# A change to a kernel

A Trainium2 kernel in raw Bass for eight cores. Each change is traced through the code before it is run; then its result is given, and at the end why.

## The inputs

From the reference program:

~~~python
kernel_name = 'mk_xattn_seq_d4_seqx_r8_9e0278'
~~~

The reference program's inputs, by name, type and shape, before any split over the cores:

~~~text
x: float32 [4, 512, 128]
ctx_1024: float32 [4, 154, 128]
L0_xattn_w_qkv: float32 [128, 384]
L0_xattn_b_qkv: float32 [384]
L0_xattn_w_ckv: float32 [128, 256]
L0_xattn_b_ckv: float32 [256]
L0_xattn_g1: float32 [128]
L0_xattn_be1: float32 [128]
L0_xattn_g2: float32 [128]
L0_xattn_be2: float32 [128]
L0_xattn_gf: float32 [128]
L0_xattn_bf: float32 [128]
L0_xattn_w1: float32 [128, 512]
L0_xattn_b1: float32 [512]
L0_xattn_w2: float32 [512, 128]
L0_xattn_b2: float32 [128]
L1_xattn_Wq1: float32 [128, 128]
L1_xattn_Wkv1: float32 [128, 256]
L1_xattn_Wo1: float32 [128, 128]
L1_xattn_bo1: float32 [128]
L1_xattn_Wq2: float32 [128, 128]
L1_xattn_Wkv2: float32 [128, 256]
L1_xattn_Wo2: float32 [128, 128]
L1_xattn_bo2: float32 [128]
L1_xattn_Wff1: float32 [128, 1024]
L1_xattn_bff1: float32 [1024]
L1_xattn_Wff2: float32 [512, 128]
L1_xattn_bff2: float32 [128]
L1_xattn_ln1_s: float32 [128]
L1_xattn_ln1_b: float32 [128]
L1_xattn_ln2_s: float32 [128]
L1_xattn_ln2_b: float32 [128]
L1_xattn_ln3_s: float32 [128]
L1_xattn_ln3_b: float32 [128]
L2_xattn_wq_m: float32 [128, 128]
L2_xattn_bq_m: float32 [128]
L2_xattn_wk_m: float32 [128, 128]
L2_xattn_bk_m: float32 [128]
L2_xattn_wv_m: float32 [128, 128]
L2_xattn_bv_m: float32 [128]
L2_xattn_g_m: float32 [128]
L2_xattn_b_m: float32 [128]
L2_xattn_wq_c: float32 [128, 128]
L2_xattn_bq_c: float32 [128]
L2_xattn_wk_c: float32 [128, 128]
L2_xattn_bk_c: float32 [128]
L2_xattn_wv_c: float32 [128, 128]
L2_xattn_bv_c: float32 [128]
L2_xattn_g_c: float32 [128]
L2_xattn_b_c: float32 [128]
L2_xattn_f0_w: float32 [128, 128]
L2_xattn_f0_b: float32 [128]
L2_xattn_f1_w: float32 [128, 128]
L2_xattn_f1_b: float32 [128]
L2_xattn_g_d: float32 [128]
L2_xattn_b_d: float32 [128]
L3_xattn_Wq: float32 [128, 128]
L3_xattn_Wk: float32 [128, 128]
L3_xattn_Wv: float32 [128, 128]
~~~

## The kernel

This version passes the check below. Parts that the changes do not touch are left out, as marked.

~~~python
from contextlib import ExitStack
import concourse.bass as bass
from concourse import mybir
F32 = mybir.dt.float32
BF16 = mybir.dt.bfloat16
ALU = mybir.AluOpType
ACT = mybir.ActivationFunctionType
AX = mybir.AxisListType
CORES = 8
P = 128
B, T, D = 4, 512, 128
SHARE = CORES // B
HALVES = 2
HT = T // HALVES
TPH = HT // P
NT = T // P
OT = T // SHARE // P
S = 154
SB = S - P
KB = 32
H, DH = 16, 8
PAIRS = H // 2
GROUPS = H // 4
TERMS = 6
KR = TERMS * DH
# ... lines 26 to 29 left out
ONES = 1.0019378662109375
FC = 4
EPS = 1e-5
# ... lines 33 to 39 stand in the diff
STACKED = 16 * 2
SLOTS = 6
OPERANDS = ([("k", a, h) for a in (CAUSAL, SELF) for h in range(HALVES)]
            + [("q", a, h) for a in (CAUSAL, SELF, CROSS) for h in range(HALVES)] + [("kc", l) for l in range(2)])
RAW_LEFT = [OPERANDS.index(key) for key in (("k", CAUSAL, 0), ("q", CAUSAL, 0), ("kc", 0))]
# ... lines 45 to 74 left out
SET_COLUMNS = [sum(n for _, n in s) for s in WEIGHT_SETS]
WEIGHT_AT = {}
for _set, _names in enumerate(WEIGHT_SETS):
    _at = 0
    for _name, _n in _names:
# ... lines 80 to 91 stand in the diff
        return [(j, t, "both") for j in range(4) for t in range(TPH)]
# ... lines 93 to 104 stand in the diff
        return 0
    return max(0, kt - TPH * hf) * P
def diagonal(c, kt):
    a, hf, _ = round_of(c)
    return a == CAUSAL and kt not in ("A", "B") and kt >= TPH * hf
ENGINES = ("PE", "ACT", "DVE", "POOL", "SP")
SLACK = 0.15
MODE_SWITCH = 0.1
TABLE_LOAD = 1.28
FILLER = 0.11
# ... lines 115 to 121 stand in the diff
def small_tiles(job):
    return job[0] in ("PV", "nm", "vc", "sel") or job[0] == "ST" and job[2] == "B"
AHEAD = {
}
# ... lines 126 to 132 stand in the diff
SEM_HOP = 0.07
PE_LATENCY = 0.15
DMA_TIME = 2.8
def plan():
    jobs = {}
    def mm(n, count=1, fp32=True):
        return ("PE", count * (0.005 + n / (592 if fp32 else 2390)))
    def act(n, count=1, columns=0):
        return ("ACT", count * (0.14 + 0.095 * columns + n / 1215))
    def dve(n, count=1):
        return ("DVE", count * (0.1 + n / 960))
# ... lines 144 to 147 left out
    def add(job, bank, stages, deps, lag=0.0):
        merged = []
        for engine, cost in stages:
            if merged and merged[-1][0] == engine:
                cost += merged.pop()[1]
            merged.append((engine, cost))
        jobs[job] = (bank, merged, [d for d in deps if d], lag)
    def norm(k, t, src, affine=True):
# ... lines 156 to 186 left out
    for key, time, after in ((("k", CAUSAL, 1), 0.9, ("sel", "kc", 0, 0)), (("k", SELF, 0), 0.9, ("nm", 0)), (("kc", 1), 0.6, ("nm", 0))):
# ... lines 188 to 193 left out
    for hf in range(HALVES):
# ... lines 195 to 201 left out
        for what in "qk":
            split((what, CAUSAL, hf), HT, turned + [("load", "w0")])
        add(("v", CAUSAL, hf), "R", [mm(P, 2), dve(HT)], turned + [("load", "bc0"), ("v_ones",),
                                                                   None if hf else ("sel", "k", CAUSAL, 0, 0)])
    add(("ctxT",), "R", [mm(P, 1.05), act(S)], [("load", "ctx")])
    split(("kc", 0), S, [("ctxT",), ("load", "w1"), ("col",)])
    add(("vc", 0), "R", [mm(D, 5), dve(P, 5)], [("ctxT",), ("load", "w1"), ("load", "bc0"), ("v_ones",),
                                                ("sel", "kc", 0, 0)])
# ... lines 210 to 216 stand in the diff
            norm(2, t, ("hat", 1, t), False)
            add(("bias", "b2", t), None, [pool(P)], [("hat", 2, t)])
            add(("turn", 2, t), "R", [mm(P, 0.55), act(P, 1, 2)], [("hat", 2, t)])
            add(("hid", t), "R", [mm(FC * P, 1, False), mm(P, 4), act(FC * P)], [("turn", 2, t), ("split",)])
            add(("ffn", 0, t), "R", [mm(D, 4), dve(P)], [("hid", t), ("bias", "b2", t)])
# ... lines 222 to 225 left out
        split(("k", SELF, hf), HT, turned)
# ... lines 227 to 242 left out
            add(("gate", t), "AB", [mm(2 * P, 2, False), mm(P, 4), act(2 * P, 2), dve(2 * P, 2), dve_sb(FC * P), ("DVE", SEM_HOP)],
                [("turn", 5, t), ("lin", t)])
# ... lines 245 to 283 left out
    steps = [(c, kt) for c in range(ROUNDS) for kt in key_tiles(c)]
    for c in range(ROUNDS):
        a, hf, g = round_of(c)
# ... lines 287 to 289 left out
        if a == CAUSAL:
            ready.append(("mask",))
            ready += [there("k", a, h) for h in range(hf + 1)] + [there("kc", 0)]
        elif a == CROSS:
            ready += [there("kc", 1)]
        units = []
        for u in max_units(c):
            key = ("S", c, *u)
# ... lines 298 to 308 stand in the diff
            n = HT - first_query(c, kt)
            columns = n if kt == "B" else 4 * n
            add(("ST", c, kt), "AB", [mm(n, 1 if kt == "B" else 4, False), act(columns)], [("nm", c), before,
                ("PV", *steps[steps.index((c, kt)) - SLOTS]) if steps.index((c, kt)) >= SLOTS else None])
            before = ("ST", c, kt)
            if diagonal(c, kt):
# ... lines 315 to 325 stand in the diff
            followers[d].append(j)
    rank = {}
    def way(j):
        if (j, 0) not in rank:
            _, stages, _, lag = jobs[j]
            rest = lag + max((way(f) for f in followers[j]), default=0.0)
            for i in reversed(range(len(stages))):
                rest += stages[i][1] + SEM_HOP
# ... lines 334 to 343 left out
    for job in jobs:
# ... lines 345 to 347 left out
    waiting = {j: len(set(d)) for j, (_, _, d, _) in jobs.items()}
    ready = {(j, 0): 0.0 for j in jobs if not waiting[j]}
    tiled, table = False, "exp"
    while ready:
# ... lines 352 to 365 left out
                               - STAY * (o[1] == "PE" and small_tiles(o[2]) != tiled)
# ... lines 367 to 381 left out
        order[e].append(j)
        now = clock[e] + SEM_HOP + (PE_LATENCY if e == "PE" else 0.0)
        if e == "PE" and bank:
# ... lines 385 to 388 left out
            continue
        done[j] = now + lag
        if j[0] == "acc":
# ... lines 392 to 398 stand in the diff
    assert len(done) == len(jobs), "jobs that wait for one another"
    return {e: order[e] for e in ENGINES}, banks, done, busy, fillers
def four_cross_attention_blocks(nc: bass.Bass, out: bass.AP, x_in, ctx_in, mask_in, rows_in, bc_in, weights_in):
    ORDER, BANK_OF, _, _, FILLERS = plan()
    nth = {}
    for engine in ENGINES:
        seen = {}
        for job in ORDER[engine]:
            seen[job[0]] = seen.get(job[0], 0) + 1
            nth[(engine, job)] = seen[job[0]]
    with ExitStack() as ctx:
        def sb(name, shape, dt=F32):
            return ctx.enter_context(nc.sbuf_tensor(name, shape, dt))
        def sem(name):
            return ctx.enter_context(nc.semaphore(name))
        x = sb("x", [P, NT, D])
        tm = sb("tm", [P, NT, D])
# ... lines 416 to 439 left out
        v_self = sb("v_self", [P, 2, NT, H, DH + 1])
        vc_a = sb("vc_a", [P, 2, H, DH + 1])
        vc_b = sb("vc_b", [P, 2, GROUPS, DH + 1])
        E = sb("E", [P, SLOTS, 4, HT])
        raw = sb("raw", [P, 12, HT])
        parts = sb("parts", [P, 12, 3, HT], BF16)
        hid0 = sb("hid0", [P, HALVES, FC, HT])
# ... lines 447 to 453 stand in the diff
        ve = sb("ve", [P, NT])
# ... lines 455 to 461 stand in the diff
        vd = sb("vd", [P, NT, D])
        qd = sb("qd", [P, OT * P])
        kx = {a: sb("kx_" + a, [P, S]) for a in "cd"}
# ... lines 465 to 468 left out
        late = sb("late", [P, 2, OT * T])
        probs = late[:, 0].rearrange("p (t k) -> p t k", t=OT)
        probs_t = late[:, 1].rearrange("p (t k n) -> p t k n", t=OT, k=NT)
# ... lines 472 to 499 left out
        def half(buf, hf):
# ... lines 501 to 518 left out
        x_loaded = [sem(f"x_loaded{i}") for i in range(HALVES)]
# ... lines 520 to 539 left out
        op_no = {key: i for i, key in enumerate(OPERANDS)}
# ... lines 541 to 545 left out
        max_joined = sem("max_joined")
        nm_step = sem("nm_step")
        nm_ready = sem("nm_ready")
# ... lines 549 to 554 stand in the diff
        var_eps = sem("var_eps")
        rstd_ready = sem("rstd_ready")
        scaled = sem("scaled")
# ... lines 558 to 569 left out
        for job in ORDER["PE"]:
# ... lines 571 to 578 left out
        def await_bank(eng, key):
            u, n = turn[key]
            eng.wait_ge(filled[u], n)
            return bank(u)
        def fills(key):
            return filled[turn[key][0]]
        def frees(key):
            return freed[turn[key][0]]
        def await_taken(eng, key):
            u, n = turn[key]
            eng.wait_ge(freed[u], n)
        def await_hat(eng, k, t):
            eng.wait_ge(hat_ready, nth[("DVE", ("hat", k, t))])
        def await_biased(eng, key, t):
            eng.wait_ge(x_biased, nth[("POOL", ("bias", key, t))])
# ... lines 594 to 607 left out
        def await_slot(eng, c, kt):
# ... lines 609 to 612 left out
            if k == key_tiles(r)[-1]:
                await_bank(eng, ("acc", r))
# ... lines 615 to 633 left out
        def pe_turn(pe, job):
            _, k, t = job
            if k in (0, 2, 3, 4, 5, 8, 9, 10):
# ... lines 637 to 643 stand in the diff
            ps = claim(pe, job)
            pe.transpose(ps[:, 0:P], src[:, t, :], ident[:, :]).then_inc(fills(job), 1)
        def pe_project(pe, job):
            what, a, hf = job
            k, *at = PROJ[a]
            name, o = at["qkv".index(what)]
# ... lines 650 to 690 left out
        def pe_scores_for_max(pe, job):
            _, c, j, i, what = job
            a, hf, g = round_of(c)
            h = 4 * g + j
            q = q_stack[0:STACK, HALVES * a + hf, h, :]
            k = k_stack[0:STACK, min(a, 1), h // 2, :]
            await_operand(pe, ("q", a, hf), g)
            if a != CROSS and what != "ctx":
                for b in ([i] if what == "half" else range(hf + 1) if a == CAUSAL else range(HALVES)):
# ... lines 700 to 705 stand in the diff
            ps = claim(pe, job)
            if what == "ctx":
                for t in range(TPH):
                    mm = pe.matmul(ps[:, t * S:(t + 1) * S], q[:, t * P:(t + 1) * P], kc,
                                   start=True, stop=True)
            elif what == "half":
                for t in range(TPH):
# ... lines 713 to 723 left out
        def pe_turn_max(pe, job):
            c = job[1]
            pe.wait_ge(nm_ready, nth[("POOL", job)])
# ... lines 727 to 735 left out
        def pe_shifted_scores(pe, job):
# ... lines 737 to 739 left out
            await_taken(pe, ("nm", c))
            ps = claim(pe, job)
            q0 = first_query(c, kt)
            for j in range(4):
# ... lines 744 to 749 left out
                k = kc_stack[0:STACK, l, h // 2, 0:P] if kt == "A" else k_stack[0:STACK, a, h // 2, kt * P:(kt + 1) * P]
                mm = pe.matmul(ps[:, j * HT:j * HT + HT - q0], k, q, start=True, stop=True)
            mm.then_inc(fills(job), 1)
        def pe_weighted_values(pe, job):
            _, c, kt = job
            a, hf, g = round_of(c)
            l = min(a, 1)
            e = slot(c, kt)
            first, last = kt == key_tiles(c)[0], kt == key_tiles(c)[-1]
# ... lines 759 to 765 stand in the diff
            await_taken(pe, ("ST", c, kt))
            if diagonal(c, kt):
                pe.wait_ge(cut_done, nth[("DVE", ("cut", c, kt))])
            ps = bank("ACC")
            q0 = first_query(c, kt)
            for j in range(4):
                h = 4 * g + j
                o = ps[KB * j:KB * j + DH + 1, q0:HT]
                if kt == "B":
# ... lines 775 to 805 left out
        def pe_ffn_out(pe, job):
            _, l, t = job
            w = pe_weight(pe, "L1_xattn_Wff2" if l else "L0_xattn_w2")
            if l:
                pe.wait_ge(hidden_ready, nth[("DVE", ("gate", t))])
            else:
                await_taken(pe, ("hid", t))
# ... lines 813 to 817 left out
        def pe_token_major(pe, job, src, w):
            pe.matmul(claim(pe, job)[:, 0:D], src, w, start=True, stop=True).then_inc(fills(job), 1)
        def pe_feature_major(pe, job, w, src):
            ps = claim(pe, job)
            pe.matmul(ps[:, 0:src.shape[-1]], w, src, start=True, stop=True).then_inc(fills(job), 1)
# ... lines 823 to 841 left out
        def pe_turn_probs(pe, job):
            _, a, t = job
            await_taken(pe, ("Sd", a, t))
# ... lines 845 to 866 left out
        def pe_job(pe, job):
# ... lines 868 to 914 left out
            elif what == "wo":
                _, a, t = job
                w = pe_weight(pe, "L1_xattn_Wo1" if a == SELF else "L1_xattn_Wo2")
                await_taken(pe, ("turn", 11 if a == SELF else 12, t))
# ... lines 919 to 969 left out
            elif what == "h2":
# ... lines 971 to 975 left out
                await_taken(pe, ("h1", t))
# ... lines 977 to 986 left out
        TABLE_AFTER = {("pt", "c"): ACT.Gelu, ("h2",): ACT.Exp}
        free_columns = iter(range(12))
        def act_fetch_for_next(act, job):
            if job[0:-1] in TABLE_AFTER and all(ORDER["ACT"].index(job) >= ORDER["ACT"].index((*job[0:-1], t))
                                                for t in range(OT)):
                act_fetch(act, TABLE_AFTER[job[0:-1]])
        def act_fetch(act, function):
# ... lines 994 to 1000 stand in the diff
            last, following = max(i for i in users if i <= at), next((i for i in users if i > at), None)
            if following is None or any(j[0:2] == ("turn", 2) for j in ORDER["ACT"][last:at]):
                return None
            had, needs = (TABLES[ORDER["ACT"][i][0]] for i in (last, following))
            return needs if needs != had else None
        def act_turn(act, job):
            _, k, t = job
            ps = await_bank(act, job)[:, 0:P]
# ... lines 1009 to 1015 left out
            r.then_inc(frees(job), 1)
            if k == 2 and table_to_fetch(job) == ACT.Gelu:
                act_fetch(act, ACT.Gelu)
        def act_lead(act, job, scale, bias):
            o = op_no[job]
            m = S if job[0] == "kc" else HT
            ps = await_bank(act, job)[:, 0:m]
            if job[0:2] == ("q", CAUSAL):
                act.activation(raw[:, o, 0:m], ps, IDN, bias=bias, scale=scale)
            act.activation(parts[:, o, 0, 0:m], ps, IDN, bias=bias, scale=scale).then_inc(lead_ready[o], 1)
        def act_job(act, job):
            what = job[0]
            if what == "col":
                ps = await_bank(act, job)
                b = at_col["L0_xattn_b_qkv"]
                act.mul(colx[:, 0:1], ps[:, b:b + 1], HEAD_SCALE[CAUSAL]).then_inc(q_bias_ready, 1)
                act.copy(col[:, :], ps[:, 0:ALL_ROWS]).then_inc(frees(job), 1)
            elif what == "ctxT":
                ps = await_bank(act, job)
                act.copy(ctx_t[:, :], ps[:, 0:S]).then_inc(frees(job), 1)
# ... lines 1036 to 1047 left out
            elif what == "sel":
                key, g = job[1:-1], job[-1]
                ps = await_bank(act, job)[0:STACK]
# ... lines 1051 to 1058 left out
                i.then_inc(frees(job), 1)
            elif what == "mid":
                o = op_no[job[1:]]
                m = S if job[1] == "kc" else HT
                await_taken(act, job[1:])
                act.copy(parts[:, o, 1, 0:m], raw[:, o, 0:m]).then_inc(mid_ready[o], 1)
# ... lines 1065 to 1070 stand in the diff
                i.then_inc(frees(job), 1)
            elif what == "ST":
                _, c, kt = job
                ps = await_bank(act, job)
                await_slot(act, c, kt)
                e = slot(c, kt)
                if kt == "B":
                    r = act.activation(e[:, 0, :], ps[:, 0:HT], ACT.Exp)
                else:
# ... lines 1080 to 1085 stand in the diff
                if c >= 2:
                    await_bank(act, ("out", c - 2))
                act.copy(acc_s[:, c % 2, :], ps[:, 0:HT]).then_inc(frees(job), 1)
                await_taken(act, job)
                act.sem_inc(acc_copied, 1)
            elif what == "hid":
                t = job[1]
                ps = await_bank(act, job).rearrange("p (m t) -> p m t", m=FC)
                act.activation(hidden(t), ps, ACT.Gelu).then_inc(frees(job), 1)
                if table_to_fetch(job) == ACT.Exp:
                    act_fetch(act, ACT.Exp)
            elif what == "lin":
                t = job[1]
                of_slot = [j[1] for j in ORDER["ACT"] if j[0] == "lin" and j[1] % 2 == t % 2]
                if of_slot.index(t) > 0:
                    act.wait_ge(hidden_ready, nth[("DVE", ("gate", of_slot[of_slot.index(t) - 1]))])
                ps = await_bank(act, job).rearrange("p (m t) -> p m t", m=FC)
                act.mul(lin_s[:, t % 2], ps, 0.5).then_inc(frees(job), 1)
            elif what == "gate":
                t = job[1]
                act.wait_ge(gate_half, nth[("PE", job)])
                ps = bank(turn[job][0])
                for i in range(2):
                    if i:
                        await_bank(act, job)
                    act.activation(gate_half_of(hidden(t), i), gate_bank(ps, i), ACT.Tanh, scale=0.851)\
                       .then_inc(tanh_ready, 1)
            elif what == "kd":
                ps = await_bank(act, job)
                act.activation(kd[:, tile_cols(job[1])], ps[:, 0:P], IDN, bias=colv("L2_xattn_bk_m")).then_inc(frees(job), 1)
            elif what == "qd":
                ps = await_bank(act, job)
                act.wait_ge(colx_ready, COLX)
                act.activation(qd[:, own(job[2])], ps[:, 0:P], IDN, bias=colx[:, 1:2], scale=0.125).then_inc(frees(job), 1)
            elif what == "wqT":
                ps = await_bank(act, job)
                act.wait_ge(parts_ready[RAW_LEFT[0]], 1)
                act.copy(wq_t[job[1]], ps[:, 0:P]).then_inc(frees(job), 1)
            elif what == "kw":
                ps = await_bank(act, job)
                act.wait_ge(parts_ready[RAW_LEFT[1 + "cd".index(job[1])]], 1)
                act.mul(kw[job[1]], ps[:, 0:S], 0.125 if job[1] == "c" else float(D) ** -0.5).then_inc(frees(job), 1)
            elif what == "kx":
                a = job[1]
                ps = await_bank(act, job)
                act.activation(kx[a][:, :], ps[:, 0:S], IDN,
                               bias=colv("L2_xattn_bk_c") if a == "c" else 0.0).then_inc(frees(job), 1)
            elif what == "Sd":
                _, a, t = job
                act.wait_ge(dmaxed, nth[("DVE", job)])
                ps = await_bank(act, job)
                act.activation(probs[:, t, 0:KEYS[a]], ps[:, 0:KEYS[a]], ACT.Exp,
                               bias=nmx[:, t:t + 1], accum_out=rsum[:, t:t + 1]).then_inc(frees(job), 1)
            elif what == "pt":
                _, a, t = job
                ps = await_bank(act, job).rearrange("p (k n) -> p k n", k=NT)
# ... lines 1142 to 1146 left out
                r.then_inc(frees(job), 1)
            elif what == "h1":
                ps = await_bank(act, job)
                act.activation(qd[:, own(job[1])], ps[:, 0:P], ACT.Gelu, bias=colv("L2_xattn_f0_b"))\
                   .then_inc(frees(job), 1)
            elif what == "h2":
                ps = await_bank(act, job)
                act.activation(to[:, job[1], :], ps[:, 0:D], ACT.Gelu).then_inc(frees(job), 1)
# ... lines 1155 to 1164 left out
        def norm_src(k, t):
            return (to if k >= 6 else xb if k == 2 else x)[:, t, :]
# ... lines 1167 to 1169 left out
        def dve_moments(dve, job):
            _, k, t = job
            src = norm_src(k, t)
            if k == 0:
                dve.wait_ge(x_loaded[t // TPH], 16)
            elif k == 1:
                dve.wait_ge(x_attended, nth[("DVE", ("att", t))])
# ... lines 1177 to 1180 left out
            elif k in (4, 5):
                await_taken(dve, ("wo", SELF if k == 4 else CROSS, t))
            elif k in (6, 8):
                await_taken(dve, ("pv", "m" if k == 6 else "c", t))
            else:
                await_taken(dve, ("h2", t))
                dve.tensor_tensor(to[:, t, :], to[:, t, :], xo[:, t, :], ALU.add).then_inc(h2_added, 1)
                dve.wait_ge(h2_added, sum(j[0:2] == ("mom", 10) for j in ORDER["DVE"][0:ORDER["DVE"].index(job) + 1]))
            dve.bn_stats(st[:, t, :], src).then_inc(stats_done, 1)
            dve.wait_ge(stats_done, nth[("DVE", job)])
            dve.bn_aggr(mv[:, t, :], st[:, t, :]).then_inc(moments, 1)
            dve.wait_ge(moments, nth[("DVE", job)])
            dve.tensor_scalar(ve[:, t:t + 1], mv[:, t, 1:2], EPS, None, ALU.add).then_inc(var_eps, 1)
        def dve_scaled(dve, job):
            _, k, t = job
# ... lines 1196 to 1202 stand in the diff
            src = norm_src(k, t)
            dve.wait_ge(rstd_ready, nth[("POOL", ("rstd", k, t))])
            if k not in AFFINE:
                dve.tensor_scalar(tm[:, t, :], src, mv[:, t, 0:1], rs[:, t:t + 1], ALU.subtract, ALU.mult)\
                   .then_inc(hat_ready, 1)
                return
            plus = AFFINE[k][1]
            dst = (xb if k == 1 else to if plus is None else xo)[:, t, :]
# ... lines 1211 to 1217 stand in the diff
            _, c, j, i, what = job
            a, hf, _ = round_of(c)
            ps = await_bank(dve, job)
            if what == "ctx":
# ... lines 1222 to 1228 stand in the diff
            dve.tensor_reduce(o, src, AX.X, ALU.max).then_inc(frees(job), 1)
        def dve_values(dve, job):
            _, a, hf = job
            ps = await_bank(dve, job)[:, 0:TPH * D].rearrange("p (t h d) -> p t h d", t=TPH, d=DH)
            o = v_self[:, a, TPH * hf:TPH * hf + TPH, :, 0:DH]
            if a == CAUSAL:
                dve.wait_ge(bc_loaded[0], 16)
                bias = bcv("L0_xattn_b_qkv").rearrange("p (h d) -> p h d", d=DH).unsqueeze(1)
                r = dve.tensor_tensor(o, ps, bias.to_broadcast([P, TPH, H, DH]), ALU.add)
            else:
                r = dve.tensor_copy(o, ps)
            r.then_inc(frees(job), 1)
        def dve_context_values(dve, job):
            l = job[1]
            ps = await_bank(dve, job)
            dve.wait_ge(bc_loaded[0], 16)
            bias = bcv("L0_xattn_b_ckv")
            o, src = vc_a[:, l, :, 0:DH], ps[:, 0:D].rearrange("p (h d) -> p h d", d=DH)
# ... lines 1247 to 1250 left out
            src = ps[:, D:2 * D].rearrange("p (g j d) -> p g j d", g=GROUPS, d=DH)
# ... lines 1252 to 1259 left out
            r.then_inc(frees(job), 1)
# ... lines 1261 to 1263 left out
        def dve_residual(dve, job, biased, t):
            ps = await_bank(dve, job)[:, 0:D]
            await_biased(dve, biased, t)
            dve.tensor_tensor(x[:, t, :], ps, xb[:, t, :], ALU.add).then_inc(frees(job), 1)
        def dve_job(dve, job):
# ... lines 1269 to 1280 left out
            elif what == "sels":
# ... lines 1282 to 1287 left out
                src = ident32.rearrange("p (i par r) -> p i par r", i=2, r=DH)
# ... lines 1289 to 1297 left out
            elif what == "kept":
                ps = await_bank(dve, job)
                dve.tensor_scalar(kept[:, :], ps[:, 0:P], 0.0, 3.0e38, ALU.is_equal, ALU.mult).then_inc(frees(job), 1)
            elif what == "cut":
                _, c, kt = job
                await_taken(dve, ("kept",))
                await_taken(dve, ("ST", c, kt))
                e = slot(c, kt)[:, :, 0:P]
                dve.tensor_tensor(e, e, kept[:, :].unsqueeze(1).to_broadcast([P, 4, P]), ALU.min).then_inc(cut_done, 1)
# ... lines 1307 to 1314 left out
            elif what in ("q", "k", "kc"):
# ... lines 1316 to 1328 left out
                i.then_inc(frees(job), 1)
# ... lines 1330 to 1338 left out
            elif what == "sel":
                key, g = job[1:-1], job[-1]
                n = S if key[0] == "kc" else HT
                ps = await_bank(dve, job)[0:STACK, 0:2 * n].rearrange("p (i t) -> p i t", i=2)
# ... lines 1343 to 1345 left out
                dve.tensor_scalar(o, ps, neg_rows[0:STACK, :], None, ALU.add).then_inc(frees(job), 1)
            elif what == "vc":
                dve_context_values(dve, job)
            elif what == "S":
                dve_unit_max(dve, job)
# ... lines 1351 to 1362 stand in the diff
                dve.tensor_tensor(o, ps[:, :, :, 0:DH],
                                  rden[:, n % 2].unsqueeze(3).to_broadcast([P, TPH, 4, DH]), ALU.mult)\
                   .then_inc(frees(job), 1)
            elif what == "att":
                t = job[1]
                for g in range(GROUPS):
                    await_taken(dve, ("out", GROUPS * (t // TPH) + g))
                dve.tensor_tensor(x[:, t, :], x[:, t, :], tm[:, t, :], ALU.add).then_inc(x_attended, 1)
# ... lines 1371 to 1374 left out
            elif what == "gate":
# ... lines 1376 to 1378 left out
                for i in range(2):
                    dve.wait_ge(tanh_ready, 2 * (nth[("ACT", job)] - 1) + i + 1)
                    lin = gate_half_of(lin_s[:, t % 2], i)
                    dve.tensor_tensor(lin, gate_bank(ps, i), lin, ALU.mult).then_inc(gated, 1)
                dve.wait_ge(gated, 2 * n)
                dve.sem_inc(freed[turn[job][0]], 1)
                dve.scalar_tensor_tensor(out=hidden(t), in0=hidden(t), scalar=1.0, in1=lin_s[:, t % 2],
                                         op0=ALU.add, op1=ALU.mult).then_inc(hidden_ready, 1)
            elif what == "vd":
                ps = await_bank(dve, job)[:, 0:D]
                dve.tensor_tensor(vd[:, job[1], :], ps, bcv("L2_xattn_bv_m"), ALU.add).then_inc(frees(job), 1)
            elif what == "own":
                dve.tensor_copy(xo[:, job[1], :], await_bank(dve, job)[:, 0:D]).then_inc(frees(job), 1)
            elif what == "vx":
                a = job[1]
                ps = await_bank(dve, job)
# ... lines 1395 to 1400 left out
                r.then_inc(frees(job), 1)
            elif what == "Sd":
                _, a, t = job
                ps = await_bank(dve, job)
                dve.tensor_reduce(nmx[:, t:t + 1], ps[:, 0:KEYS[a]], AX.X, ALU.max, negate=True).then_inc(dmaxed, 1)
            elif what == "pv":
                _, a, t = job
                await_taken(dve, ("Sd", a, t))
                dve.reciprocal(rinv[:, t:t + 1], rsum[:, t:t + 1]).then_inc(rinv_ready, 1)
                dve.wait_ge(rinv_ready, nth[("DVE", job)])
                ps = await_bank(dve, job)
                dve.scalar_tensor_tensor(out=to[:, t, :], in0=ps[:, 0:D], scalar=rinv[:, t:t + 1], in1=xo[:, t, :],
                                         op0=ALU.mult, op1=ALU.add).then_inc(frees(job), 1)
# ... lines 1414 to 1419 left out
        def pool_bias(pool, job):
# ... lines 1421 to 1426 left out
            elif key == "c":
                await_hat(pool, 7, t)
            else:
# ... lines 1430 to 1435 stand in the diff
                if nth[("POOL", job)] == 1:
                    await_taken(pool, ("sel", "kc", 0, 0))
                if job[1] == "k":
# ... lines 1439 to 1442 left out
            elif what == "qzero":
                if nth[("POOL", job)] == 1:
# ... lines 1445 to 1447 left out
            elif what == "colx":
                await_taken(pool, ("col",))
                for o, src in ((1, colv("L2_xattn_bq_m")), (2, colv("L2_xattn_bq_c"))):
                    pool.tensor_scalar(colx[:, o:o + 1], src, 0.125, None, ALU.mult).then_inc(colx_ready, 1)
            elif what == "split":
                pool.wait_ge(rows_loaded, 16)
                pool.wait_ge(rows_again, 32)
                pool.tensor_scalar(row_terms[:, :], rows[:, :], 1.0, None, ALU.mult).then_inc(rows_split, 1)
                pool.wait_ge(rows_split, 1)
                pool.tensor_tensor(row_rest[:, :], rows[:, :], row_terms[:, :], ALU.subtract).then_inc(rows_split, 1)
                pool.wait_ge(rows_split, 2)
                second, third = slice(KB, 2 * KB), slice(2 * KB, 3 * KB)
                pool.tensor_scalar(row_terms[second, :], row_rest[second, :], 1.0, None, ALU.mult).then_inc(rows_split, 1)
                pool.tensor_scalar(row_terms[third, :], row_rest[third, :], 1.0, None, ALU.mult).then_inc(rows_split, 1)
# ... lines 1462 to 1465 left out
                pool.tensor_scalar(row_terms[third, :], row_rest[third, :], 1.0, None, ALU.mult).then_inc(rows_split, 1)
                pool.wait_ge(rows_split, 6)
            elif what == "rstd":
                t = job[2]
                pool.wait_ge(var_eps, nth[("DVE", ("mom", *job[1:]))])
                pool.tensor_tensor(rs[:, t:t + 1], ve[:, t:t + 1], nhalf[:, 0:1], ALU.pow).then_inc(rstd_ready, 1)
            elif what == "bias":
                pool_bias(pool, job)
            elif what == "nm":
                c = job[1]
                n = nth[("POOL", job)]
                if joined(c):
# ... lines 1478 to 1489 stand in the diff
            pool.memset(identb[:, :], 0.0).then_inc(consts, 1)
            pool.wait_ge(consts, 2)
            for m in (ident, identb):
# ... lines 1493 to 1496 left out
            for job in ORDER["POOL"]:
# ... lines 1498 to 1511 left out
        def sp_job(sp, job):
# ... lines 1513 to 1521 left out
            elif what == "mid":
# ... lines 1523 to 1526 left out
                for slot0, n, part, same in Q_RUNS if key[0] == "q" else K_RUNS:
                    sp.wait_ge((lead_ready, mid_ready, parts_ready)[part if same else n - 1][o], 1)
                    src = parts[:, o, part:part + (1 if same else n), 0:m]
                    sp.dma_start(dram[:, slot0:slot0 + n, :], src.to_broadcast([P, n, m]) if same else src)\
                      .then_inc(bounced[o], 16)
            elif what == "stk":
# ... lines 1533 to 1535 left out
                if key[0] == "q":
                    sp.wait_ge(q_zeroed, nth[("POOL", ("qzero", HALVES * key[1] + key[2]))])
                else:
                    sp.wait_ge(ones_rows, nth[("POOL", ("ones", *key))])
                sp.wait_ge(bounced[o], BOUNCED)
                src = dram.rearrange("(pr par r) k t -> par (r k) pr t", par=2, r=DH)
                for par in range(2):
                    sp.dma_start(stack(par), src[par]).then_inc(stacked[o], 16)
# ... lines 1544 to 1548 left out
        def _(sp):
            xv = x_in.rearrange("(t p) d -> p t d", p=P)
            for hf in range(HALVES):
                sp.dma_start(half(x, hf), half(xv, hf)).then_inc(x_loaded[hf], 16)
# ... lines 1553 to 1556 left out
            sp.wait_ge(stored, 16 * OT)
# ... lines 1558 to 1578 left out
    for core in range(CORES):
# ... lines 1580 to 1587 left out
    for core in range(CORES):
# ... lines 1589 to 1591 left out
~~~

## The check

Each version is built for the chip and then run in the instruction-level simulator with its race detector on. The run must end, and the outputs must be finite and agree with the reference within bounds. A version can fail by a data race, a semaphore race, a deadlock, NaN or inf, wrong values, a read of memory that it has not written, or a refusal by the build. The simulator fills memory that was never written with NaN and refuses most reads of bytes that still belong to an earlier tile.

## Change 1, to the kernel above

~~~diff
--- before.py
+++ after.py
@@ -33,7 +33,9 @@
 MASKED = -1.0e30
 CAUSAL, SELF, CROSS = 0, 1, 2
 HEAD_SCALE = {CAUSAL: float(DH) ** -0.5, SELF: 0.125, CROSS: 0.125}
-ROUNDS = 3 * HALVES * GROUPS
+PASSES = ((CAUSAL, 0, None), (CAUSAL, 1, None), (SELF, 0, 0), (SELF, 0, 1), (SELF, 1, None), (CROSS, 0, None),
+          (CROSS, 1, None))
+ROUNDS = len(PASSES) * GROUPS
 Q_RUNS = ((0, 3, 0, True), (3, 2, 1, True), (5, 1, 2, True))
 K_RUNS = ((5, 1, 0, False), (3, 2, 0, False), (0, 3, 0, False))
 BOUNCED = 16 * len(Q_RUNS)
@@ -80,12 +82,18 @@
         WEIGHT_AT[_name] = (_set, _at, _n)
         _at += _n
 def round_of(c):
-    return c // (HALVES * GROUPS), c // GROUPS % HALVES, c % GROUPS
+    return (*PASSES[c // GROUPS][0:2], c % GROUPS)
+def part_of(c):
+    return PASSES[c // GROUPS][2]
+def last_round(a, hf, g):
+    return max(i for i, p in enumerate(PASSES) if p[0:2] == (a, hf)) * GROUPS + g
 def key_tiles(c):
     a, hf, _ = round_of(c)
     if a == CAUSAL:
         return tuple(range(TPH * (hf + 1))) + ("A", "B")
-    return tuple(range(NT)) if a == SELF else ("A", "B")
+    if a == SELF:
+        return tuple(range(NT)) if part_of(c) is None else tuple(range(TPH * part_of(c), TPH * (part_of(c) + 1)))
+    return ("A", "B")
 def max_units(c):
     a, hf, _ = round_of(c)
     if a == CAUSAL and hf == 0:
@@ -93,12 +101,12 @@
     if a == CAUSAL:
         return [u for j in range(4) for u in ((j, 0, "self"), (j, 1, "self"), (j, 0, "ctx"))]
     if a == SELF and hf == 0:
-        return [(j, kh, "half") for kh in range(HALVES) for j in range(4)]
+        return [(j, part_of(c), "half") for j in range(4)]
     if a == SELF:
         return [(j, t, "self") for j in range(4) for t in range(TPH)]
     return [(j, 0, "ctx") for j in range(4)]
 def joined(c):
-    return round_of(c)[0:2] in ((CAUSAL, 1), (SELF, 0))
+    return round_of(c)[0:2] == (CAUSAL, 1)
 def first_query(c, kt):
     a, hf, _ = round_of(c)
     if a != CAUSAL or kt in ("A", "B"):
@@ -115,7 +123,7 @@
 FILLED_SHARE = 0.85
 FILLED_FROM = 0.4
 TABLE_STAY = 3.0
-TABLE_OF = {"ST": "exp", "gate": "exp", "hid": "gelu", "Sd": "exp", "h1": "gelu", "h2": "gelu"}
+TABLE_OF = {"ST": "exp", "scale": "exp", "gate": "exp", "hid": "gelu", "Sd": "exp", "h1": "gelu", "h2": "gelu"}
 BEGIN = {"PE": 1.95, "ACT": 3.2, "DVE": 1.4, "POOL": 1.9, "SP": 2.7}
 COLD_UNTIL = 7.0
 STAY = 2.0
@@ -126,7 +134,7 @@
 def group_of(job):
     what = job[0]
     if what in ("S", "nm", "ST", "PV", "acc", "out"):
-        return (what, *round_of(job[1])[0:2])
+        return (what, *PASSES[job[1] // GROUPS])
     return job[0:4] if what in ("sel", "mid", "stk") else job
 ROTATING = ("R0", "R1", "R2")
 PAIRED = ("A", "B")
@@ -210,7 +218,7 @@
     split(("kc", 1), S, [("ctxT",), ("later",)])
     add(("vc", 1), "R", [mm(D, 5), dve(P, 5)], [("ctxT",), ("later",)])
     for hf in range(HALVES):
-        outs = [[("out", GROUPS * (HALVES * a + hf) + g) for g in range(GROUPS)] for a in range(3)]
+        outs = [[("out", last_round(a, hf, g)) for g in range(GROUPS)] for a in range(3)]
         for t in tiles_of(hf):
             add(("att", t), None, [dve(P)], outs[CAUSAL])
             norm(1, t, ("att", t))
@@ -298,11 +306,21 @@
             need = list(ready)
             if a == SELF:
                 need += [there("k", a, h) for h in ([u[1]] if u[2] == "half" else range(HALVES))]
+            if part_of(c) == 1:
+                need += [("nm", c - GROUPS)]
             n = {"both": (u[1] + 1) * P + S, "ctx": 2 * S, "half": T,
                  "self": T if a == SELF else (u[1] + TPH + 1) * P}[u[2]]
             add(key, "R", [mm(n + P * (a == CAUSAL and u[2] != "ctx"), 1, False), dve(n)], need)
             units.append(key)
-        add(("nm", c), "R", ([dve(8)] if joined(c) else []) + [("POOL", 0.67 + 2 * SEM_HOP), ("PE", 0.17), act(2 * HT, 2)], units)
+        if part_of(c) == 1:
+            units.append(("ST", c - GROUPS, TPH - 1))
+        add(("nm", c), "R", ([dve(8)] if joined(c) or part_of(c) == 1 else [])
+            + [("POOL", (0.93 if part_of(c) == 1 else 0.67) + 2 * SEM_HOP), ("PE", 0.17), act(2 * HT, 2)], units)
+        if part_of(c) == 0:
+            add(("nma", c), None, [("POOL", 0.25)], [("nm", c)])
+        if part_of(c) == 1:
+            add(("scale", c), None, [("POOL", 0.5 + SEM_HOP), act(8), ("DVE", 0.25)],
+                [("nm", c), ("nma", c - GROUPS), ("out", c - GROUPS)])
         before = ("ST", c - 1, key_tiles(c - 1)[-1]) if c else None
         pv = ("acc", c - 1) if c else None
         for i, kt in enumerate(key_tiles(c)):
@@ -315,11 +333,12 @@
                 add(("cut", c, kt), None, [dve_sb(4 * P)], [before, ("kept",)])
             add(("PV", c, kt), "ACC" if i == 0 else None, [("PE", 0.01 + n / 592)],
                 [("cut", c, kt) if diagonal(c, kt) else before, pv] + ([("v", a, hf), ("v", a, 0)] if a == CAUSAL else
-                                [("v", a, 0), ("v", a, 1)] if a == SELF else [])
+                                [("v", a, h) for h in range(HALVES) if part_of(c) in (None, h)] if a == SELF else [])
                 + ([("vc", min(a, 1))] if a != SELF else []))
             pv = ("PV", c, kt)
         add(("acc", c), None, [act(HT)], [pv, ("out", c - 2) if c >= 2 else None])
-        add(("out", c), "R", [mm(P, 1.05), ("DVE", 0.25 + SEM_HOP)], [("acc", c)])
+        add(("out", c), "R", [mm(P, 1.05), ("DVE", {None: 0.25, 0: 0.11, 1: 0.5}[part_of(c)] + SEM_HOP)],
+            [("acc", c), ("scale", c) if part_of(c) == 1 else None])
     followers = {j: [] for j in jobs}
     for j, (_, _, deps, _) in jobs.items():
         for d in deps:
@@ -392,7 +411,7 @@
             free["ACC"] = now
         elif bank and j[0] != "PV":
             free[banks[j]] = now
-        for f in set(followers[j]):
+        for f in dict.fromkeys(followers[j]):
             waiting[f] -= 1
             if not waiting[f]:
                 ready[(f, 0)] = max(done[d] for d in jobs[f][2]) if jobs[f][2] else 0.0
@@ -447,7 +466,10 @@
         acc_s = sb("acc_s", [P, 2, HT])
         mx = sb("mx", [P, ROUNDS, 2, TPH, 4])
         nm = sb("nm", [P, ROUNDS, TPH, 4, NEG], BF16)
-        nmr = sb("nmr", [P, ROUNDS, TPH, 4])
+        nmr = sb("nmr", [P, 4, TPH, 4])
+        nma = sb("nma", [P, GROUPS, TPH, 4])
+        nmd = sb("nmd", [P, GROUPS, TPH, 4])
+        first_sums = sb("first_sums", [P, GROUPS, TPH, 4, DH + 1])
         rden = sb("rden", [P, 2, TPH, 4])
         st = sb("st", [P, NT, 6])
         mv = sb("mv", [P, NT, 2])
@@ -455,7 +477,6 @@
         rs = sb("rs", [P, NT])
         xo = sb("xo", [P, OT, D])
         to = sb("to", [P, OT, D])
-        t1 = sb("t1", [P, OT, D])
         xob = sb("xob", [P, OT, D])
         fo = sb("fo", [P, OT * P])
         kd = sb("kd", [P, T])
@@ -549,6 +570,11 @@
         slot_read = sem("slot_read")
         acc_copied = sem("acc_copied")
         rden_ready = sem("rden_ready")
+        nma_ready = sem("nma_ready")
+        nmd_step = sem("nmd_step")
+        factor_ready = sem("factor_ready")
+        sums_scaled = sem("sums_scaled")
+        sums_joined = sem("sums_joined")
         x_attended = sem("x_attended")
         stats_done = sem("stats_done")
         moments = sem("moments")
@@ -637,7 +663,7 @@
                 await_hat(pe, {8: 7}.get(k, k), t)
             elif k in (11, 12):
                 for g in range(GROUPS):
-                    await_taken(pe, ("out", GROUPS * (HALVES * (k - 10) + t // TPH) + g))
+                    await_taken(pe, ("out", last_round(k - 10, t // TPH, g)))
             else:
                 await_taken(pe, ("ffn", 1, t))
             src = xo if k in (8, 9, 10) else x if k == 7 else tm
@@ -700,6 +726,8 @@
                     await_operand(pe, ("k", a, b), g)
             if what in ("both", "ctx"):
                 await_operand(pe, ("kc", min(a, 1)), g)
+            if part_of(c) == 1:
+                await_taken(pe, ("nm", c - GROUPS))
             if a == CAUSAL:
                 pe.wait_ge(mask_ready, 1)
             kc = kc_stack[0:STACK, min(a, 1), h // 2, :]
@@ -759,7 +787,7 @@
             if first:
                 claim(pe, ("acc", c))
                 if a != CROSS:
-                    for b in range(hf + 1) if a == CAUSAL else range(HALVES):
+                    for b in range(hf + 1) if a == CAUSAL else range(HALVES) if part_of(c) is None else (part_of(c),):
                         await_taken(pe, ("v", a, b))
                 if a != SELF:
                     pe.wait_ge(vc_cleared, 4 * nth[("DVE", ("vc", l))])
@@ -994,7 +1022,7 @@
             o = next(free_columns)
             act.wait_ge(consts, 5)
             act.activation(unused[:, o:o + 1], nhalf[:, 0:1], function)
-        TABLES = {"ST": ACT.Exp, "hid": ACT.Gelu, "gate": ACT.Exp}
+        TABLES = {"ST": ACT.Exp, "scale": ACT.Exp, "hid": ACT.Gelu, "gate": ACT.Exp}
         def table_to_fetch(job):
             at = ORDER["ACT"].index(job)
             users = [i for i, j in enumerate(ORDER["ACT"]) if j[0] in TABLES]
@@ -1065,6 +1093,8 @@
             elif what == "nm":
                 ps = await_bank(act, job)
                 a, hf, g = round_of(job[1])
+                if part_of(job[1]) == 1:
+                    await_bank(act, ("ST", job[1] - GROUPS, TPH - 1))
                 for r in (0, TILE_ROWS):
                     i = act.copy(q_stack[r:r + NEG, HALVES * a + hf, 4 * g + r // TILE_ROWS:4 * g + 4:2, :],
                                  ps.bitcast(BF16)[r:r + NEG, 0:2 * HT].rearrange("p (i t) -> p i t", i=2))
@@ -1080,6 +1110,11 @@
                     m = HT - first_query(c, kt)
                     r = act.activation(e[:, :, 0:m], ps.rearrange("p (j t) -> p j t", j=4)[:, :, 0:m], ACT.Exp)
                 r.then_inc(frees(job), 1)
+            elif what == "scale":
+                c = job[1]
+                act.wait_ge(nmd_step, 2 * nth[("POOL", job)])
+                d = nmd[:, c % GROUPS]
+                act.activation(d, d, ACT.Exp).then_inc(factor_ready, 1)
             elif what == "acc":
                 c = job[1]
                 ps = await_bank(act, job)
@@ -1196,7 +1231,7 @@
             if k == 1:
                 dve.wait_ge(bc_loaded[1], 16)
             dve.wait_ge(moments, nth[("DVE", ("mom", k, t))])
-            dve.scalar_tensor_tensor(out=(tm if k == 1 else t1)[:, t, :], in0=norm_src(k, t), scalar=mv[:, t, 0:1],
+            dve.scalar_tensor_tensor(out=tm[:, t, :], in0=norm_src(k, t), scalar=mv[:, t, 0:1],
                                      in1=bcv(AFFINE[k][0]), op0=ALU.subtract, op1=ALU.mult).then_inc(scaled, 1)
         def dve_hat(dve, job):
             _, k, t = job
@@ -1211,7 +1246,7 @@
             dve.wait_ge(scaled, nth[("DVE", ("scl", k, t))])
             if plus is None:
                 await_biased(dve, "m" if k == 6 else "c", t)
-            dve.scalar_tensor_tensor(out=dst, in0=(tm if k == 1 else t1)[:, t, :], scalar=rs[:, t:t + 1],
+            dve.scalar_tensor_tensor(out=dst, in0=tm[:, t, :], scalar=rs[:, t:t + 1],
                                      in1=xob[:, t, :] if plus is None else bcv(plus),
                                      op0=ALU.mult, op1=ALU.add).then_inc(hat_ready, 1)
         def dve_unit_max(dve, job):
@@ -1222,7 +1257,7 @@
                 w = 1 if joined(c) else 0
                 o, src = mx[:, c, w, :, j], ps[:, 0:TPH * S].rearrange("p (t s) -> p t s", s=S)
             elif what == "half":
-                o, src = mx[:, c, i, :, j], ps.rearrange("p (t s) -> p t s", s=HT)
+                o, src = mx[:, c, 0, :, j], ps.rearrange("p (t s) -> p t s", s=HT)
             else:
                 m = T if a == SELF else (TPH * hf + i + 1) * P + (S if what == "both" else 0)
                 o, src = mx[:, c, 0, i, j:j + 1], ps[:, 0:m]
@@ -1351,12 +1386,32 @@
             elif what == "nm":
                 c = job[1]
                 await_max_units(dve, c)
-                dve.tensor_tensor(mx[:, c, 0], mx[:, c, 0], mx[:, c, 1], ALU.max).then_inc(max_joined, 1)
+                if joined(c):
+                    dve.tensor_tensor(mx[:, c, 0], mx[:, c, 0], mx[:, c, 1], ALU.max).then_inc(max_joined, 1)
+                else:
+                    dve.tensor_scalar(mx[:, c, 0], mx[:, c, 0], 0.0, None, ALU.max).then_inc(max_joined, 1)
+            elif what == "scale":
+                c = job[1]
+                dve.wait_ge(factor_ready, nth[("ACT", job)])
+                await_taken(dve, ("out", c - GROUPS))
+                u = first_sums[:, c % GROUPS]
+                dve.tensor_tensor(u, u, nmd[:, c % GROUPS].unsqueeze(3).to_broadcast([P, TPH, 4, DH + 1]), ALU.mult)\
+                   .then_inc(sums_scaled, 1)
             elif what == "out":
                 c = job[1]
                 _, hf, g = round_of(c)
-                n = nth[("DVE", job)]
                 ps = await_bank(dve, job)[:, 0:HT].rearrange("p (t j e) -> p t j e", t=TPH, e=KB)
+                u = first_sums[:, g]
+                if part_of(c) == 0:
+                    dve.tensor_copy(u, ps[:, :, :, 0:DH + 1]).then_inc(frees(job), 1)
+                    return
+                if part_of(c) == 1:
+                    dve.wait_ge(sums_scaled, nth[("DVE", ("scale", c))])
+                    dve.tensor_tensor(u, ps[:, :, :, 0:DH + 1], u, ALU.add).then_inc(sums_joined, 1)
+                    dve.wait_ge(sums_joined, sum(j[0] == "out" and part_of(j[1]) == 1
+                                                 for j in ORDER["DVE"][0:ORDER["DVE"].index(job) + 1]))
+                    ps = u
+                n = sum(j[0] == "out" and part_of(j[1]) != 0 for j in ORDER["DVE"][0:ORDER["DVE"].index(job) + 1])
                 dve.reciprocal(rden[:, n % 2], ps[:, :, :, DH]).then_inc(rden_ready, 1)
                 dve.wait_ge(rden_ready, n)
                 o = half(tm, hf)[:, :, KB * g:KB * g + KB].rearrange("p t (j d) -> p t j d", d=DH)
@@ -1430,6 +1485,9 @@
                 await_taken(pool, {"bo1": ("ffn", 0, t), "bo2": ("wo", SELF, t), "bff2": ("wo", CROSS, t)}[key])
             o, src = (xob, xo) if key in "mc" else (xb, x)
             pool.tensor_tensor(o[:, t, :], src[:, t, :], bcv(BIASES[key]), ALU.add).then_inc(x_biased, 1)
+        def nm_steps(job):
+            return sum(3 if part_of(j[1]) == 1 else 2
+                       for j in ORDER["POOL"][0:ORDER["POOL"].index(job) + 1] if j[0] == "nm")
         def pool_job(pool, job):
             what = job[0]
             if what == "ones":
@@ -1478,12 +1536,29 @@
                     pool.wait_ge(max_joined, nth[("DVE", job)])
                 else:
                     await_max_units(pool, c)
-                m, hi, lo, r = mx[:, c, 0], nm[:, c, :, :, 0], nm[:, c, :, :, 1], nmr[:, c]
+                m, hi, lo, r = mx[:, c, 0], nm[:, c, :, :, 0], nm[:, c, :, :, 1], nmr[:, c % 4]
+                steps = nm_steps(job)
+                if part_of(c) == 1:
+                    pool.wait_ge(nma_ready, nth[("POOL", ("nma", c - GROUPS))])
+                    pool.tensor_tensor(m, m, nma[:, c % GROUPS], ALU.subtract).then_inc(nm_step, 1)
+                    pool.wait_ge(nm_step, steps - 2)
                 pool.tensor_scalar(hi, m, -1.0, None, ALU.mult).then_inc(nm_step, 1)
-                pool.wait_ge(nm_step, 2 * n - 1)
+                pool.wait_ge(nm_step, steps - 1)
                 pool.tensor_tensor(r, m, hi, ALU.add).then_inc(nm_step, 1)
-                pool.wait_ge(nm_step, 2 * n)
+                pool.wait_ge(nm_step, steps)
                 pool.tensor_scalar(lo, r, -1.0, None, ALU.mult).then_inc(nm_ready, 1)
+            elif what == "nma":
+                c = job[1]
+                pool.wait_ge(nm_ready, nth[("POOL", ("nm", c))])
+                pool.tensor_tensor(nma[:, c % GROUPS], nm[:, c, :, :, 0], nm[:, c, :, :, 1], ALU.add)\
+                    .then_inc(nma_ready, 1)
+            elif what == "scale":
+                c, n = job[1], nth[("POOL", job)]
+                d = nmd[:, c % GROUPS]
+                pool.wait_ge(nm_ready, nth[("POOL", ("nm", c))])
+                pool.tensor_tensor(d, nm[:, c, :, :, 0], nm[:, c, :, :, 1], ALU.add).then_inc(nmd_step, 1)
+                pool.wait_ge(nmd_step, 2 * n - 1)
+                pool.tensor_tensor(d, d, nma[:, c % GROUPS], ALU.subtract).then_inc(nmd_step, 1)
         @block.gpsimd
         def _(pool):
             pool.memset(ident[:, :], 0.0).then_inc(consts, 1)
~~~

### Trace

1. The hunks in order.
- `PASSES` has seven entries; `ROUNDS` goes from 24 to 28. (SELF, 0) is walked twice, rounds 8-11 (part 0) and 12-15 (part 1).
- `round_of`, `part_of`, `last_round` and `key_tiles` index by pass. Part 0 gets tiles 0, 1 and part 1 gets tiles 2, 3.
- `max_units` gives four "half" units per part; `joined` narrows to (CAUSAL, 1).
- `TABLE_OF`, `group_of` and `outs` follow. The plan gains `nma` and `scale` jobs and a DVE stage of `nm` for part 1.
- `set(followers)` becomes `dict.fromkeys`.
- Buffers: `nmr` shrinks; `nma`, `nmd`, `first_sums` are new; `t1` goes. Five semaphores are new.
- PE: waits for `turn` 11/12, for part 1 scores and for part values.
- ACT: `TABLES`, an extra wait in `nm`, a `scale` job.
- DVE: `tm` replaces `t1`, slot 0 for "half", `nm` by two branches, `scale`, `out` by parts.
- Pool: `nm_steps`, a third step in `nm`, `nma`, `scale`.

2. Indices. c=8: `PASSES[2]` = (SELF, 0, 0), g=0. c=11: g=3. c=12: `PASSES[3]`, part 1. c=27: (CROSS, 1, None), g=3. `last_round(SELF, 0, 2)` = 3*4+2 = 14, a round that writes normalised output. `last_round(CAUSAL, 1, 0)` = 4. The old formula would no longer fit for SELF and CROSS, and its printed uses for them are replaced.

3. Does the arithmetic of part 1 hold? PE waits `await_taken(pe, ("nm", c - GROUPS))` before the part 1 scores, so `q_stack` already carries the rows of -m0. The maximum read is m1 - m0. DVE takes the maximum with 0.0, giving M - m0. Pool subtracts `nma` = -m0, which gives M. `hi` and `lo` then hold -M. `nmd` = -M + m0, and its exponential is the factor for the first sums. The sums agree if these steps run in that order.

4. May ACT overwrite the q rows while shifted scores of part 0 still read them? For c=12 it waits `await_bank(act, ("ST", 8, 1))`, the filled count raised by the last matmul of tile 1. Tile 0 was issued earlier, and the Trainium skill's TensorE page says matmuls complete in program order. The part 1 max scores have been read, because `nm` follows their reductions. Closed.

5. `first_sums` at g=0: round 8 `out` copies nine columns from PSUM and raises its freed count. `scale` for c=12 on DVE waits for `factor_ready` and `await_taken(dve, ("out", 8))`, then multiplies in place and raises `sums_scaled`. `out` 12 waits for that count, adds, raises `sums_joined`, waits for its own count, then takes the reciprocal. One PSUM input per instruction; the written output is SBUF. Nothing unwritten is read, and `n` skips part 0, matching `rden_ready`.

6. `nmd`: Pool `scale` number 1 raises `nmd_step` to 1, waits 2*1-1 = 1, then raises it to 2; ACT waits 2*1. For number 4 the values are 7 and 8. ACT exponentiates in place and DVE waits for it. `nma` for c=8 waits for `nm_ready` before reading both halves. Both operands are SBUF, as Pool needs. These chains close.

7. `nm_step`: rounds without part 1 raise it twice and part 1 three times. If all rounds before 12 precede it on Pool, the base is 24, `steps` is 27, and the waits are for 25, 26 and 27. Each follows the matching increment on the same queue, so the counts fit. `nmr[:, c % 4]` is reused with the reads and writes on one queue and `nm_step` waits between them.

8. `t1` becoming `tm`: k=6 and later write `tm[:, t]` after attention 11/12 and norm 5 on that tile were consumed through the matmul chains leading to `pv`. Space: `t1` frees OT*D*4 = 1024 bytes and `nmr` 640. `first_sums` adds 1152, `nma` and `nmd` 128 each, `mx` 256, plus four rounds of `nm`. The growth is small.

9. Now the new DVE work in `nm` for part 1. DVE runs `await_max_units(dve, c)` and then `dve.tensor_scalar(mx[:, c, 0], mx[:, c, 0], 0.0, None, ALU.max).then_inc(max_joined, 1)`. Who waits for that increment? The Pool text is `if joined(c):`, then `pool.wait_ge(max_joined, nth[("DVE", job)])`, else `await_max_units(pool, c)`. The `if` line is 1477, directly before the hunk that begins at 1478, and it is unchanged. `joined(12)` tests `(SELF, 0) == (CAUSAL, 1)`, which is false.

10. So Pool at c=12 waits only for the four "half" reductions to free their banks, the same event DVE waits for. Next it waits for `nma_ready`, which depends on `nm` of round 8 and says nothing about the clamp. Then it issues `pool.tensor_tensor(m, m, nma[:, c % GROUPS], ALU.subtract)` with m = `mx[:, 12, 0]`. This reads and writes the bytes that DVE's clamp reads and writes.

11. Could some other wait order the pair? On Pool the later `nm_step` waits are its own increments. ACT's wait on ST and PE's wait on `nm_ready` come after Pool's first access. The plan puts the DVE stage ahead of the POOL stage, but that gives only queue positions; the Trainium skill's overview says engines run in parallel and meet only through semaphores. A later `max_joined` wait by Pool cannot help, since joined rounds 4-7 are the only ones and their counts need not cover round 12's clamp. The same gap occurs for rounds 13, 14 and 15.

12. Consequence if timing goes badly: a clamp landing after the subtraction turns M into max(M, 0), or one write is lost. Even when timing is kind, the pair has no ordering for the race detector.

13. Ranking: the plan's dependencies (`scale` on `nm`, `nma`, `out`; part 1 scores on the earlier `nm`) show no cycle, and no illegal operand or unwritten read was found. The unordered DVE and Pool accesses to `mx[:, 12..15, 0]` exist on every schedule. The forecast is a data race on `mx`, with wrong values only a possible later effect.

Verdict before the run: it fails with a data race (chance of passing: 4 in 100).

### Result

The version failed with a data race.

~~~text
RaceCondition: Single-core race (core 0)
READ(mx) without proper synchronization with prior op WRITE(mx) which is DVE instruction #295, but this READ is only synchronized with DVE instructions through #294.
Prior Instruction I-5141 : DVE TensorScalarPtr wait:S[bank_freed_R0]>=58 out=[dt.float32@mx_set+192:[[448, 128], [1, 8]]] in=[dt.float32@mx_set+192:[[448, 128], [1, 8]], 0] op0=AluOpType.max reverse0=False op1=AluOpType.bypass reverse1=False apply_transpose=False is_tensor_scalar_addr=False is_scalar_tensor_tensor=False is_tensor_tensor_scan=False negate_second_output=False  update:S[max_joined]++1
Current Instruction I-5919 :  PL TensorTensor wait:S[nma_ready]>=1 out=[dt.float32@mx_set+192:[[448, 128], [1, 8]]] in=[dt.float32@mx_set+192:[[448, 128], [1, 8]], dt.float32@nma_set:[[32, 128], [1, 8]]] op=AluOpType.subtract  update:S[nm_step]++1
~~~

## Trying a fix

Steps 9 to 11 found this fault. I-5141, DVE #295, is the clamp on `mx`; offset 192 = 12*16 is round 12. I-5919, Pool's subtraction, holds `nma_ready>=1` and is ordered only through DVE #294. Pool's part 1 branch needs the `max_joined` wait.

~~~diff
--- before.py
+++ after.py
@@ -1533,5 +1533,5 @@
                 c = job[1]
                 n = nth[("POOL", job)]
-                if joined(c):
+                if joined(c) or part_of(c) == 1:
                     pool.wait_ge(max_joined, nth[("DVE", job)])
                 else:
~~~

Every DVE `nm` job raises `max_joined` once in either branch, and the plan gives part 1 a DVE stage before its Pool stage, so the count exists and is reached. It covers rounds 12 to 15. No space is added. The remaining risk is a second fault behind the first, in the reused q rows, the rescaled sums or a left-out line; the recounted chains for these close. Chance of passing: 82 in 100.

The patched version passed the check.

The run confirms that the one condition cures the fault: Pool now waits for the clamp in rounds 12 to 15. It adds no order beyond what the shared bytes of `mx` need and gives up no part of the change. The build and the simulator's check passed; the patched version was not run on a chip. The forecast's word that the other chains close rests partly on left-out lines, such as the body of `await_max_units`.

## Why change 1 failed

The deciding rule comes from the code and the Trainium skill's overview: engines run in parallel and synchronise only through semaphores, so Pool needs a wait that covers the DVE instruction that rewrites the bytes, such as a wait for its increment. Before the change `joined` held for every round with a DVE stage in `nm`, so one predicate chose both the stage and the wait. A chip is exposed too; whether values would go wrong there was not tested.

The trace in hindsight. The forecast of the trace was right. Steps 9 and 10 decided it.

Step 12 is false in "turns M into max(M, 0)". With the clamp late, slot 0 holds m1 - m0; subtracting -m0 gives m1, so the late clamp yields max(m1, 0).

Step 10's "waits only for the four" reductions rests on the left-out body of `await_max_units`; the message agrees that the wait stops short of the clamp but does not name the reductions. Step 8's ordering of `tm` reuse rests on left-out lines.

The recounts in steps 6 and 7 and the byte counts in step 8 hold. The patched version's pass settles, for the simulator, the doubts about `tm`, the `nm_step` counts and the `first_sums` chain.

To carry over. When a change adds an in-place stage on one engine for some rounds, check that the next engine's choice of wait covers every one of those rounds, especially when the same change also narrows the predicate that selects the wait.
